# A change to a kernel

A Trainium2 kernel in raw Bass for eight cores. Each change is traced through the code before it is run; then its result is given, and at the end why.

## The inputs

From the reference program:

~~~python
kernel_name = 'mk_hybrid_d2_jaxref_1024_d737d4'
~~~

The reference program's inputs, by name, type and shape, before any split over the cores:

~~~text
L0_attn_a_x: float32 [8, 2048, 1024]
L0_attn_a_W_qkv: float32 [3072, 1024]
L0_attn_a_W_out: float32 [1024, 1024]
L0_attn_a_b_out: float32 [1024]
L0_attn_b_W_q: float32 [1024, 1024]
L0_attn_b_W_k: float32 [1024, 1024]
L0_attn_b_W_v: float32 [1024, 1024]
L0_attn_b_W_o: float32 [1024, 1024]
L0_attn_b_k_lod1: float32 [64, 2048]
L0_attn_b_v_lod1: float32 [64, 2048]
L0_attn_b_k_lod2: float32 [64, 2048]
L0_attn_b_v_lod2: float32 [64, 2048]
L0_ffn_w12: float32 [8, 2048, 1024]
L0_ffn_w3: float32 [8, 1024, 1024]
L0_ffn_shared_w1: float32 [4096, 1024]
L0_ffn_shared_w2: float32 [4096, 1024]
L0_ffn_shared_w3: float32 [1024, 4096]
L0_ffn_router_w: float32 [8, 1024]
L0_ffn_expert_bias: float32 [8]
L1_attn_a_W_DQ: float32 [1024, 32]
L1_attn_a_b_DQ: float32 [32]
L1_attn_a_W_UQ: float32 [32, 1024]
L1_attn_a_b_UQ: float32 [1024]
L1_attn_a_W_DKV: float32 [1024, 32]
L1_attn_a_b_DKV: float32 [32]
L1_attn_a_W_UK: float32 [32, 1024]
L1_attn_a_b_UK: float32 [1024]
L1_attn_a_W_UV: float32 [32, 1024]
L1_attn_a_b_UV: float32 [1024]
L1_attn_a_W_QR: float32 [32, 256]
L1_attn_a_b_QR: float32 [256]
L1_attn_a_W_KR: float32 [1024, 32]
L1_attn_a_b_KR: float32 [32]
L1_attn_a_W_O: float32 [1024, 1024]
L1_attn_a_b_O: float32 [1024]
L1_attn_b_Wq_w: float32 [1024, 1024]
L1_attn_b_Wq_b: float32 [1024]
L1_attn_b_Wk_w: float32 [1024, 1024]
L1_attn_b_Wk_b: float32 [1024]
L1_attn_b_Wv_w: float32 [1024, 1024]
L1_attn_b_Wv_b: float32 [1024]
L1_attn_b_Wo_w: float32 [1024, 1024]
L1_attn_b_Wo_b: float32 [1024]
L1_ffn_ln_gamma: float32 [1024]
L1_ffn_ln_beta: float32 [1024]
L1_ffn_mu: float32 [1024, 16, 16]
L1_ffn_scale: float32 [1]
L1_ffn_w1: float32 [16, 1024, 256]
L1_ffn_b1: float32 [16, 256]
L1_ffn_w2: float32 [16, 256, 1024]
L1_ffn_b2: float32 [16, 1024]
~~~

## The kernel

This version passes the check below. Parts that the changes do not touch are left out, as marked.

~~~python
import numpy as np
import ml_dtypes
from contextlib import ExitStack, contextmanager
import concourse.bass as bass
import concourse.mybir as mybir
from concourse.bass_utils import run_bass_kernel_spmd
F32 = mybir.dt.float32
BF16 = mybir.dt.bfloat16
AF = mybir.ActivationFunctionType
ALU = mybir.AluOpType
AX = mybir.AxisListType
BF = ml_dtypes.bfloat16
D = 1024
N = 2048
NT = N // 128
# ... lines 16 to 19 left out
MT = 39
ENGINES = ("tensor", "vector", "scalar", "gpsimd", "sync")
ALL_STEPS = ("l0a", "moe", "l0b", "moe", "l1a", "smoe", "l1b", "smoe")
def _f(a):
    return np.ascontiguousarray(np.asarray(a), dtype=np.float32)
# ... lines 25 to 27 left out
def prep_weights(I):
    W = {}
# ... lines 30 to 39 left out
    for u in range(4):
        for half in range(2):
            part = w12[:, 1024 * half + 256 * u:1024 * half + 256 * (u + 1), :]
            wu[u, :, :, :, 256 * half:256 * (half + 1)] = part.reshape(
                8, 256, 8, 128).transpose(0, 3, 2, 1)
    for v in range(2):
        part = w3[:, 512 * v:512 * (v + 1), :]
# ... lines 47 to 49 left out
    W["moe_sw12_p"] = _f(s12.reshape(2, 32, 128, 8, 128).transpose(1, 4, 3, 0, 2).reshape(
        32, 128, 8, 256))
    W["moe_sw3_p"] = _f(np.asarray(I["L0_ffn_shared_w3"]).T.reshape(
        8, 4, 128, 1024).transpose(0, 2, 1, 3))
    W["moe_router_p"] = _part(np.asarray(I["L0_ffn_router_w"]).T)
# ... lines 55 to 61 stand in the diff
    W["m_pcol"] = _f(np.stack([ar, 4096 * (1 - keep)], 1))
    W["moe_ebias_row"] = _f(np.asarray(I["L0_ffn_expert_bias"]).reshape(1, 8))
    for k in "qk":
        w = np.asarray(I["L0_attn_b_W_" + k]).T
        W[f"l0b_w{k}_p"] = _f(w.reshape(8, 128, 8, 128).transpose(2, 1, 0, 3))
    W["l0b_wv_p"] = _f(np.asarray(I["L0_attn_b_W_v"]).T.reshape(8, 128, 4, 256).transpose(
# ... lines 68 to 73 left out
    rr = np.arange(128)
# ... lines 75 to 146 left out
class P:
# ... lines 148 to 156 left out
    def sem(self, name):
        if name not in self.sems:
            self.sems[name] = self.es.enter_context(self.nc.semaphore(name))
            self.cnt[name] = 0
        return self.sems[name]
    def put(self, eng, fn, inc, wait):
        w = []
        for it in wait:
            if it is None:
                continue
            self.sem(it[0])
            if self.passed[eng].get(it[0], 0) >= it[1]:
                continue
            self.passed[eng][it[0]] = it[1]
            w = [x for x in w if x[0] != it[0]] + [it]
        tok = None
        if inc:
            self.sem(inc)
            self.cnt[inc] += 16 if inc.startswith("D") else 1
            tok = (inc, self.cnt[inc])
        self.q[eng].append((fn, inc, w))
        return tok
    def mm(self, fn, wait=(), inc=True):
        return self.put("tensor", fn, "pe" if inc else None, wait)
    def ve(self, fn, wait=()):
        return self.put("vector", fn, "dve", wait)
    def sc(self, fn, wait=()):
        return self.put("scalar", fn, "act", wait)
    def po(self, fn, wait=()):
        return self.put("gpsimd", fn, "gp", wait)
    def _emit(self, eng, fn, inc, wait):
# ... lines 188 to 193 left out
        return self.put(eng, fn, inc, w + list(wait or []))
    def t(self, fn, wait=None):
        return self._emit("tensor", fn, "pe", wait)
    def v(self, fn, wait=None):
        return self._emit("vector", fn, "dve", wait)
    def s(self, fn, wait=None):
        return self._emit("scalar", fn, "act", wait)
    def g(self, fn, wait=None):
        return self._emit("gpsimd", fn, "gp", wait)
    def dma(self, fn, wait=None, q="sync", sem=None):
        return self._emit(q, fn, sem or ("Dsy" if q == "sync" else "Dgp"), wait)
    def dwait(self, tok, eng=None):
# ... lines 206 to 214 left out
    def group(self, fns, wait=()):
        nn = len(fns)
        tok = None
        for i, fn in enumerate(fns):
            tok = self.mm(lambda e, fn=fn, i=i: fn(e, i == 0, i == nn - 1),
                          wait if i == 0 else (), inc=(i == nn - 1))
        return tok
# ... lines 222 to 259 left out
def _sbt(nc, name, shape, dt):
    _UNIQ[0] += 1
    return nc.sbuf_tensor(f"{name}_{_UNIQ[0]}", shape, dt)
# ... lines 263 to 265 left out
def make_ctx(nc, es, p, W, io_names):
    c = Ctx()
    c.nc, c.es, c.p, c.W = nc, es, p, W
    c.hbm = {}
    for name, arr in W.items():
        dt = BF16 if arr.dtype == BF else F32
        c.hbm[name] = nc.dram_tensor(name, list(arr.shape), dt, kind="ExternalInput").ap()
    for name, shape, kind in io_names:
        c.hbm[name] = nc.dram_tensor(name, shape, F32, kind=kind).ap()
# ... lines 275 to 281 left out
    c.ones_bf = sb("ones_bf", [128, 128], BF16)
# ... lines 283 to 285 left out
    c.tri = sb("tri", [128, 128], BF16)
# ... lines 287 to 293 left out
    tok = p.dma(lambda e: e.dma_start(
        out=c.tri[:], in_=c.hbm["mask_step"][:, STEP_OFF:STEP_OFF + 128]))
    for nm, dst in (("ident_bf", c.ident), ("ones_col_bf", c.ones_col_bf),
                    ("ones_row_bf", c.ones_row_bf)):
        tok = p.dma(lambda e, nm=nm, dst=dst: e.dma_start(out=dst[:], in_=c.hbm[nm]))
# ... lines 299 to 303 left out
        self.free = []
def ln_bufs(c, E, double=False, lend=None):
    L = Ctx()
    def new(name, n, d):
        return lend(n, d) if lend else E(_sbt(c.nc, name, [128, n], d))[:]
    L.nb = 2 if double else 4
    L.xb = [new(f"nxb{i}", 512, BF16) for i in range(L.nb)]
    L.sq = [new(f"nsq{i}", 512, BF16) for i in range(L.nb)]
    L.nx = 2 if double else 3
    L.xm = [new(f"nxm{i}", 512, F32) for i in range(L.nx)]
    L.mean = [new(f"nmean{i}", 512, F32) for i in range(2)]
    L.msq = new("nmsq", 512, F32)
    L.rs = new("nrs", 512, F32)
    L.double = double
    L.done = []
    return L
def ln_with(blocks, work, n):
    cur, due = iter(()), 0.0
    for nb in blocks:
        if nb is None:
            due += n / 8.0
            while due >= 1.0:
                next(cur, None)
                due -= 1.0
        else:
            for _ in cur:
                pass
            cur, due = work(nb), 0.0
    for _ in cur:
        pass
def ln_blocks(c, L, banks, ytok, gcol=None, bcol=None, gtok=()):
# ... lines 335 to 339 left out
        sl = slice(512 * nb, 512 * (nb + 1))
# ... lines 341 to 365 left out
        bsq.free = [var]
# ... lines 367 to 386 left out
    for _ in sums(0):
        yield None
    for nb in range(4):
        ahead = sums(nb + 1) if nb < 3 else iter(())
        ytok[nb] = []
        sl = slice(512 * nb, 512 * (nb + 1))
# ... lines 393 to 412 left out
        for _ in ahead:
            pass
        bsum.free = [ym]
        mean_f[nb % 2] = sb
        L.done = [sb, y, rs_t[nb], ym]
        yield nb
def load_wide(c, name, dst, col0, cols, sem, wait=()):
    src = c.hbm[name].rearrange("(i p) c -> p i c", p=128)
    tok = None
    for h in range(2):
        tok = c.p.put("gpsimd", lambda e, h=h: e.dma_start(
            out=dst[:, 4 * h:4 * h + 4, :], in_=src[:, 4 * h:4 * h + 4, col0:col0 + cols]),
            sem, wait)
# ... lines 426 to 428 left out
        self.banks = banks
# ... lines 430 to 442 left out
        b.free = free
# ... lines 444 to 447 left out
    def one(self, force=False):
# ... lines 449 to 471 left out
def emit_attn(c, cfg):
    p, nc = c.p, c.nc
    causal = cfg["causal"]
    scale = cfg["scale"]
    with scope(c) as ses:
        E = ses.enter_context
# ... lines 478 to 485 left out
        nb_t = E(_sbt(nc, "anbt", [128, 8], F32))
        nbias = [E(_sbt(nc, f"anb{i}", [128, 1], F32)) for i in range(2)]
        qa = [E(_sbt(nc, f"aqa{i}", [128, N], BF16)) for i in range(4)]
        ps = E(_pst(nc, "aps", [128, 8 * 512], F32))
        bank = [Bank(ps[:, 512 * i:512 * (i + 1)]) for i in range(8)]
# ... lines 491 to 498 left out
        def load_qk(pr, wait=()):
            w_t[pr] = [load_wide(c, cfg["w" + k], wqk[pr % 2][j], cfg[k + "off"] + 128 * pr,
                                 128, f"Dw{k}{pr % 2}", wait) for j, k in enumerate("qk")]
# ... lines 502 to 504 left out
        for j, nm in enumerate(("bq_col", "bk_col", "bout_col")):
# ... lines 506 to 510 left out
        ytok = {}
# ... lines 512 to 515 left out
        def nxt(banks):
            rot[0] += 1
            return banks[rot[0] % len(banks)]
# ... lines 519 to 533 left out
        def qk_block(pr, j, nb, b, wait=()):
# ... lines 535 to 544 left out
            if cfg.get("bq_col"):
                ev = p.ve(lambda e: e.tensor_scalar(
                    dst[:, sl], b.ap, bcols[:, 8 * j + pr:8 * j + pr + 1], s,
                    ALU.add, ALU.mult), [tok] + b_t + list(wait))
            else:
                ev = p.ve(lambda e: e.tensor_scalar_mul(dst[:, sl], b.ap, s),
                          [tok] + list(wait))
# ... lines 552 to 558 left out
        def square(pr, j, nb):
            src = (qa[pr] if j == 0 else kt_[pr % 2])[:, 512 * nb:512 * (nb + 1)]
            return p.ve(lambda e: e.tensor_mul(nb_sq[:], src, src),
                        [qk_t[(pr, j, nb)], nb_free[0]])
# ... lines 563 to 614 left out
        with scope(c) as les:
            L = ln_bufs(c, les.enter_context)
# ... lines 617 to 652 left out
        o_sb = E(_sbt(nc, "aosb", [128, 512], F32))
        s_sb = E(_sbt(nc, "assb", [128, 512], F32))
# ... lines 655 to 658 left out
        ob, sb_ = bank[4], bank[5]
        fl = Fill([bank[6], bank[7]])
        for _ in bound(0, n_last[0]):
# ... lines 662 to 699 left out
        fin = [None, None]
# ... lines 701 to 749 left out
        def weigh(t):
            pr, qb, kt, first, last = steps[t]
            if causal and kt >= 4 * qb:
                q0, pb, ex = lo(qb, kt), pt[t % 4], exps[t]
# ... lines 754 to 778 left out
def moe_hbm(c):
    nc = c.nc
# ... lines 781 to 787 stand in the diff
def moe_cast(c, n, wait=()):
    for _ in range(n):
# ... lines 790 to 793 left out
        rows = slice(128 * e8, 128 * e8 + 128)
        c.mw_t = c.p.put("gpsimd", lambda e, u=u, rows=rows: e.dma_start(
            out=c.mw[u][rows, :], in_=c.hbm["moe_u"][u, rows, :]), "Dmc", wait)
def emit_moe(c):
    p, nc = c.p, c.nc
    moe_cast(c, 48)
    off = bass.IndirectOffsetOnAxis
    with scope(c) as ses:
        E = ses.enter_context
        ring = [E(_sbt(nc, f"mrg{i}", [128, DC, 512], BF16)) for i in range(6)]
        sw12 = [E(_sbt(nc, f"msw{i}", [128, DC, 256], BF16)) for i in range(2)]
        sw3 = [E(_sbt(nc, f"msx{i}", [128, 4, 1024], BF16)) for i in range(2)]
# ... lines 806 to 819 stand in the diff
        def nxt(banks):
# ... lines 821 to 826 stand in the diff
                    out=sw12[k % 2][:], in_=c.hbm["moe_sw12_p"][k]), f"Dms{k % 2}", wait)
        def load_s3(u, wait=()):
# ... lines 829 to 832 left out
                    "Dmr", ())
        for k in range(2):
# ... lines 835 to 841 stand in the diff
        xe_free = [None]
        xe_t = {}
        x_add = {}
        ytok = {}
        sbk = [bank[0:3]]
        kk = [0]
        def shared12(u, cc, nb):
            k = 4 * u + cc
            w12 = sw12[k % 2]
            sl = slice(512 * nb, 512 * (nb + 1))
            b1, b2 = nxt(sbk[0]), nxt(sbk[0])
# ... lines 853 to 859 stand in the diff
            kk[0] += 1
            sv = p.sc(lambda e: e.activation(sil[r][:], b1.ap, AF.Silu), [m1, sil_free[r]])
            b1.free = [sv]
            xv = p.ve(lambda e: e.tensor_tensor(xe[cc][:, sl], b2.ap, sil[r][:], ALU.mult),
                      [m2, sv, xe_free[0]])
# ... lines 865 to 869 left out
        def shared():
            for u in range(8):
# ... lines 872 to 878 left out
                for nb in range(4):
                    sl = slice(512 * nb, 512 * (nb + 1))
                    for dc in range(DC):
                        b = nxt(sbk[0])
                        mm = p.group([lambda e, s0, s1, i=i, b=b, sl=sl, dc=dc, w3=w3: e.matmul(
# ... lines 884 to 889 stand in the diff
                        x_add[dc, nb] = ad
                        b.free = [ad]
# ... lines 892 to 894 left out
                load_s3(u + 2, [mm])
        sh = shared()
# ... lines 897 to 902 stand in the diff
            spare = [0]
            def lend(n, d):
# ... lines 905 to 909 left out
            L = ln_bufs(c, F, lend=lend)
            yst = [F(_sbt(nc, f"myst{i}", [128, 1024], BF16)) for i in range(2)]
            eb, iot, thr16, pcol = (f32("meb", [8]), f32("mio", [MT]), f32("mth", [NT]),
                                    f32("mpc", [2]))
# ... lines 914 to 934 stand in the diff
            def work(nb):
                yt = ytok[nb]
                for nt in range(4 * nb, 4 * nb + 4):
                    r_mm[0] = p.group([lambda e, s0, s1, i=i, nt=nt: e.matmul(
                        rb.ap[:, 8 * nt:8 * nt + 8], c.yT[i][:, 128 * nt:128 * (nt + 1)],
# ... lines 940 to 961 left out
            y_hbm = list(yst_t)
            c_t = []
            sbk[0] = bank[0:1] + bank[4:8]
            def choose():
                V = lambda fn, w=(): p.ve(fn, w)
                s1 = p.sc(lambda e: e.activation(
# ... lines 968 to 1031 left out
                b0 = V(lambda e: e.tensor_tensor(same[:, 1:MT], acc[:, 1:MT], acc[:, 0:MT - 1],
                                                 ALU.is_equal), [a, b0])
                b0 = V(lambda e: e.tensor_scalar(same[:], same[:], pcol[:, 1:2], None, ALU.mult),
                       [b0, cst])
                b0 = V(lambda e: e.scalar_tensor_tensor(same[:], acc[:], 128.0, same[:],
# ... lines 1037 to 1042 stand in the diff
                    cum[:], cum[:], st[:].unsqueeze(1).broadcast_to([128, NT, 8]), ALU.add), [a])
                a = V(lambda e: e.tensor_tensor(
                    cum[:].rearrange("p n x -> p (n x)"), cum[:].rearrange("p n x -> p (n x)"),
                    b1.ap[:, 0:128], ALU.add), [a])
                b1.free = [a]
                ca = a
# ... lines 1049 to 1116 stand in the diff
                b = nxt(bank)
                tv = b.ap.bitcast(BF16)
# ... lines 1119 to 1124 left out
                ev = p.ve(lambda e, tv=tv: e.tensor_copy(
# ... lines 1126 to 1134 left out
            for i in range(MT):
                for u in range(4):
# ... lines 1137 to 1141 left out
                    unit_free[k] = mm
                    load_unit(k + 6)
                    xt_free[i] = mm
                    r = u % 2
                    sv = p.sc(lambda e, r=r, b=b: e.activation(
# ... lines 1147 to 1153 stand in the diff
                    yield 8
                    if u == 1 and i + 1 < MT:
                        tok_turn(i + 1)
                        yield 2
                mm, ht_t[i] = turn(hg, hgT, hv, ht_free.get(i - 1))
# ... lines 1159 to 1177 left out
            r_done.extend(out_t + [unit_free[6 * MT - 1 - x] for x in range(6)])
        r_done = []
        gb = [[ring[a][:].rearrange("p i x -> p (i x)").bitcast(F32)[
# ... lines 1181 to 1201 stand in the diff
                both(nt + 1)
                for h in range(2):
                    b = nxt(bank)
# ... lines 1205 to 1223 left out
        share = (3072.0 - 640.0 - 480.0) / (MT * 54.0)
        for x in routed():
            n_rt += x
            while n_sh[0] - 640.0 < share * n_rt:
# ... lines 1228 to 1234 stand in the diff
        p.barall()
def emit_l0b(c):
    p, nc = c.p, c.nc
    SC = 1.0 / 8.0
    with scope(c) as ses:
        E = ses.enter_context
        qa = [E(_sbt(nc, f"bqa{i}", [128, N], BF16)) for i in range(8)]
# ... lines 1242 to 1258 left out
        nb_t = E(_sbt(nc, "bnbt", [128, 8], F32))
        nbias = [E(_sbt(nc, f"bnb{i}", [128, 2], F32)) for i in range(2)]
        ps = E(_pst(nc, "bps", [128, 8 * 512], F32))
        bank = [Bank(ps[:, 512 * i:512 * (i + 1)]) for i in range(8)]
        fb = [bank[2], bank[3]]
# ... lines 1264 to 1270 left out
        def load_qk(pr, wait=()):
# ... lines 1272 to 1274 left out
        def load_v(g, wait=()):
# ... lines 1276 to 1293 left out
        c_t = p.dma(lambda e: e.dma_start(out=eb2[:], in_=c.hbm["l0b_e128"]))
        ytok = {}
        rot = [0]
        def nxt(banks):
            rot[0] += 1
            return banks[rot[0] % len(banks)]
# ... lines 1300 to 1353 left out
        pair = [0]
        hs_free = [None]
        t1_free = [None]
        sq_free = [None]
# ... lines 1358 to 1460 left out
        first = project(0)
        with scope(c) as les:
            L = ln_bufs(c, les.enter_context)
# ... lines 1464 to 1481 left out
        o_sb = E(_sbt(nc, "bosb", [128, 512], F32))
        s_sb = E(_sbt(nc, "bssb", [128, 512], F32))
# ... lines 1484 to 1624 left out
        ob, sb_ = bank[4], bank[5]
        streams = []
        def add_stream(gen, first=False):
# ... lines 1628 to 1640 left out
        def one(force=False):
# ... lines 1642 to 1676 left out
        fin = [None]
# ... lines 1678 to 1707 left out
        def weigh(t):
# ... lines 1709 to 1716 left out
            elif kind == "edge":
                m, r, k = m_t[(pr, qb, j)]
                ex = p.ve(lambda e: e.scalar_tensor_tensor(
# ... lines 1720 to 1794 left out
def emit_l1a(c):
    p, nc = c.p, c.nc
    SC = float(1.0 / np.sqrt(160.0))
    with scope(c) as ses:
        E = ses.enter_context
        wc = E(_sbt(nc, "lwc", [128, DC, 96], BF16))
        bc = E(_sbt(nc, "lbc", [96, 1], F32))
        wuq = E(_sbt(nc, "lwuq", [33, 1024], BF16))
        wuk = E(_sbt(nc, "lwuk", [128, 8, 65], BF16))
        wqr = E(_sbt(nc, "lwqr", [33, 8, 65], BF16))
# ... lines 1805 to 1810 left out
        ka = E(_sbt(nc, "lka", [128, N], BF16))
        cq = E(_sbt(nc, "lcq", [33, N], BF16))
        vl = E(_sbt(nc, "lvl", [128, NT, 32], BF16))
        qc = [E(_sbt(nc, f"lqc{i}", [128, 512], BF16)) for i in range(2)]
        qa = [E(_sbt(nc, f"lqa{i}", [128, 4, 512], BF16)) for i in range(2)]
        pt = [E(_sbt(nc, f"lpt{i}", [128, 2, 512], BF16)) for i in range(4)]
        sqk = E(_sbt(nc, "lsqk", [65, 512], BF16))
        mxk = E(_sbt(nc, "lmxk", [128, 8], F32))
        mxq = E(_sbt(nc, "lmxq", [128, 8], F32))
        nbt = E(_sbt(nc, "lnbt", [128, 4], F32))
        nbias = [E(_sbt(nc, f"lnb{i}", [128, 1], F32)) for i in range(2)]
        o_sb = E(_sbt(nc, "losb", [128, 512], F32))
        s_sb = E(_sbt(nc, "lssb", [128, 512], F32))
        ol = [[E(_sbt(nc, f"lol{i}{j}", [128, 512], BF16)) for j in range(2)]
              for i in range(2)]
        ps = E(_pst(nc, "lps", [128, 8 * 512], F32))
        bank = [Bank(ps[:, 512 * i:512 * (i + 1)]) for i in range(8)]
        def cast_in(dst, name, sem):
            return p.put("gpsimd", lambda e: e.dma_start(out=dst, in_=c.hbm[name]), sem, ())
        wc_t = cast_in(wc[:], "l1a_wc", "Dl0")
        for d, n in ((wuq, "l1a_wuq_aug"), (wuk, "l1a_wuk_aug"), (wqr, "l1a_wqr_aug"),
                     (wuv, "l1a_wuvT"), (buv, "l1a_buv_col")):
            wq_t = cast_in(d[:], n, "Dl1")
# ... lines 1834 to 1836 left out
        z_t = p.po(lambda e: e.memset(ka[64:128, :], 0.0))
        for i in range(2):
            z_t = p.po(lambda e, i=i: e.memset(qa[i][64:128, :, :], 0.0))
        p.ve(lambda e: e.memset(ka[64:65, :], 1.0), [z_t])
        one_t = p.ve(lambda e: e.memset(cq[32:33, :], 1.0))
        rot = [0]
# ... lines 1843 to 1865 stand in the diff
                b = bank[nb % 2]
# ... lines 1867 to 1880 stand in the diff
                    tv = tb.ap.bitcast(BF16)[:, 0:32]
                    tr = p.mm(lambda e, tv=tv, kt=kt: e.transpose(
                        tv, ka[0:32, 128 * kt:128 * (kt + 1)], c.ident[0:32, 0:32]),
                        tb.free + [k_t[nb]])
# ... lines 1885 to 1941 stand in the diff
                    b = nxt(fb)
                    w = b.free + [wo_t, wq_t]
                    for j in range(4):
                        h = 4 * g + j
                        mm = p.mm(lambda e, h=h, j=j, h2=h2, b=b: e.matmul(
# ... lines 1947 to 1951 left out
                    ev = p.ve(lambda e, g=g, h2=h2, b=b: e.tensor_copy(
# ... lines 1953 to 1972 left out
        ol_free = {}
        def outproj(qb):
            sl = slice(512 * qb, 512 * (qb + 1))
            for oc in range(DC):
# ... lines 1977 to 1983 left out
                b.free = [p.ve(lambda e, oc=oc, b=b: e.scalar_tensor_tensor(
                    c.xT[oc][:, sl], b.ap, bout[:, oc:oc + 1], c.xT[oc][:, sl],
                    ALU.add, ALU.add), [mm])]
                ol_free[qb] = mm
                yield
        sps = [ps[:, 1024 * i:1024 * (i + 1)].rearrange("p (h x) -> p h x", h=2)
# ... lines 1990 to 1996 stand in the diff
            while n > 0 and fill:
                try:
                    next(fill[0])
# ... lines 2000 to 2005 left out
        fin = [None]
# ... lines 2007 to 2022 left out
        def av_step(t):
            u, kt = steps[t]
            first, last = kt == 0, kt == NT - 1
            for dst, b in ((0, ob), (1, sb_)):
                w = [exps[(t, 0)], exps[(t, 1)]] + v_t[-1:] + (b.free if first else [])
                for j in range(4):
                    pb = pt[(2 * t + j // 2) % 4]
                    lhs = vl[:, kt, :] if dst == 0 else c.ones_bf[:, 0:32]
                    mm = p.mm(lambda e, j=j, pb=pb, lhs=lhs, b=b: e.matmul(
                        b.ap[32 * j:32 * j + 32, :], lhs, pb[:, j % 2, :],
                        start=first, stop=last, tile_position=(0, 32 * j)),
                        w, inc=(dst == 1 and j == 3))
                    w = ()
            avs[t] = mm
# ... lines 2037 to 2047 stand in the diff
            u, kt = steps[t]
            if kt == 0 and u + 1 < 8:
                fill.append(prep(u + 1))
            if t == 0:
                fill.append(out_weights())
# ... lines 2053 to 2061 left out
def emit_smoe(c):
    p, nc = c.p, c.nc
    RING = 4
    with scope(c) as ses:
        E = ses.enter_context
# ... lines 2067 to 2077 left out
        mt = E(_sbt(nc, "smt", [128, NT], F32))
        zt = E(_sbt(nc, "szt", [128, NT], F32))
# ... lines 2080 to 2084 left out
        bank = [Bank(ps[:, 512 * i:512 * (i + 1)]) for i in range(8)]
# ... lines 2086 to 2101 left out
        def load_four(q, wait=()):
# ... lines 2103 to 2111 left out
        for nm, dst in (("sm_gamma_col", gcol[:]), ("sm_beta_col", bcol[:]),
                        ("sm_b1_p", b1[:])):
# ... lines 2114 to 2116 left out
        one_t = p.ve(lambda e: e.memset(one1[:], 1.0))
        rot = [0]
        def nxt(banks):
            rot[0] += 1
            return banks[rot[0] % len(banks)]
        work = bank[4:6]
        tsp = bank[6:8]
        with scope(c) as les:
            L = ln_bufs(c, les.enter_context, double=True)
# ... lines 2126 to 2370 left out
        for nb in range(4):
# ... lines 2372 to 2417 left out
        for nb in range(4):
# ... lines 2419 to 2436 left out
    _ = (inputs["L0_attn_b_v_lod1"], inputs["L0_attn_b_k_lod2"],
         inputs["L0_attn_b_v_lod2"])
    W = prep_weights(inputs)
# ... lines 2440 to 2450 left out
~~~

## The check

Each version is built for the chip and then run in the instruction-level simulator with its race detector on. The run must end, and the outputs must be finite and agree with the reference within bounds. A version can fail by a data race, a semaphore race, a deadlock, NaN or inf, wrong values, a read of memory that it has not written, or a refusal by the build. The simulator fills memory that was never written with NaN and refuses most reads of bytes that still belong to an earlier tile.

## Change 1, to the kernel above

~~~diff
--- before.py
+++ after.py
@@ -55,7 +55,7 @@
     ar = np.arange(128)
     W["m_ltri"] = (ar[:, None] < ar[None, :]).astype(BF)
     W["m_idf"] = np.eye(128, dtype=np.float32)
-    W["m_tokid"] = _f(ar[:, None] + 128 * np.arange(16)[None, :])
+    W["m_iop"] = _f(np.tile(ar, (128, 1)))
     W["m_iota"] = _f(np.tile(np.arange(MT), (128, 1)))
     W["m_thr"] = _f(np.tile(128 * np.arange(16), (128, 1)))
     keep = ar % 8 == ar // 16
@@ -781,7 +781,6 @@
     dt = lambda n, s, d: nc.dram_tensor(n, s, d, kind="Internal").ap()
     c.mw = [dt(f"mwbf{u}", [1024, 4096], BF16) for u in range(6)]
     c.ytok = dt("mytok", [N, 1024], BF16)
-    c.slots = dt("mslots", [MT * 128, 2], F32)
     c.mout = dt("mout", [MT * 128, 1024], F32)
     c.mw_n = 0
     c.mw_t = None
@@ -806,14 +805,12 @@
         rsl = E(_sbt(nc, "mrs", [128, DC, 8], BF16))
         tri = E(_sbt(nc, "mtri", [128, 128], BF16))
         idf = E(_sbt(nc, "midf", [128, 128], F32))
-        tokid = E(_sbt(nc, "mtid", [128, NT], F32))
-        slt = E(_sbt(nc, "mslt", [128, MT, 2], F32))
+        slt = E(_sbt(nc, "mslt", [128, MT], F32))
         xe = [E(_sbt(nc, f"mxe{i}", [128, N], BF16)) for i in range(4)]
         sil = [E(_sbt(nc, f"msil{i}", [128, 512], F32)) for i in range(2)]
         tokx = E(_sbt(nc, "mtokx", [128, MT], mybir.dt.uint32))
         widx = E(_sbt(nc, "mwidx", [128, MT], mybir.dt.uint32))
         posu = [E(_sbt(nc, f"mposu{i}", [128, NT], mybir.dt.uint32)) for i in range(2)]
-        pair = E(_sbt(nc, "mpair", [128, 2, NT, 2], F32))
         ps = E(_pst(nc, "mps", [128, 8 * 512], F32))
         bank = [Bank(ps[:, 512 * i:512 * (i + 1)]) for i in range(8)]
         rot = [0]
@@ -821,6 +818,7 @@
             rot[0] += 1
             return banks[rot[0] % len(banks)]
         s12_t, s3_t = {}, {}
+        last_mm = [None]
         def load_s12(k, wait=()):
             if k < 32:
                 s12_t[k] = p.put("gpsimd", lambda e: e.dma_start(
@@ -835,7 +833,7 @@
             load_s12(k)
         load_s3(0)
         load_s3(1)
-        for nm, dst in (("m_ltri", tri), ("m_idf", idf), ("m_tokid", tokid)):
+        for nm, dst in (("m_ltri", tri), ("m_idf", idf)):
             cst = p.put("sync", lambda e, nm=nm, dst=dst: e.dma_start(
                 out=dst[:], in_=c.hbm[nm]), "Dmq", ())
         sil_free = [None, None]
@@ -853,7 +851,7 @@
             m1 = p.group([lambda e, s0, s1, i=i: e.matmul(
                 b1.ap, w12[:, i, 0:128], c.yT[i][:, sl], start=s0, stop=s1)
                 for i in range(DC)], b1.free + [s12_t[k], ytok[nb][-1]])
-            m2 = p.group([lambda e, s0, s1, i=i: e.matmul(
+            last_mm[0] = m2 = p.group([lambda e, s0, s1, i=i: e.matmul(
                 b2.ap, w12[:, i, 128:256], c.yT[i][:, sl], start=s0, stop=s1)
                 for i in range(DC)], b2.free)
             r = kk[0] % 2
@@ -884,6 +882,7 @@
                             b.ap, w3[:, i, 128 * dc:128 * (dc + 1)], xe[i][:, sl],
                             start=s0, stop=s1) for i in range(4)],
                             b.free + [s3_t[u], xe_t[nb]])
+                        last_mm[0] = mm
                         ad = p.ve(lambda e, b=b, sl=sl, dc=dc: e.tensor_tensor(
                             c.xT[dc][:, sl], c.xT[dc][:, sl], b.ap, ALU.add),
                             [mm, x_add.get((dc, nb))])
@@ -897,6 +896,24 @@
         n_sh = [0.0]
         def go():
             n_sh[0] += next(sh, 0)
+        last_row = []
+        unit_t = {}
+        unit_free = {}
+        def load_unit(k, wait=()):
+            if k >= 6 * MT:
+                return
+            i, u = k // 6, k % 6
+            def fetch(e):
+                if not last_row:
+                    last_row.append(e.to_reg(1023))
+                return e.indirect_dma_start(
+                    ring[u][:].rearrange("p i x -> p (i x)"), None, c.mw[u],
+                    off(ap=widx[:, i:i + 1], axis=0), bounds_check=last_row[0],
+                    oob_is_err=False)
+            unit_t[k] = p.put("gpsimd", fetch, f"Dmu{u}",
+                              [unit_free.get(k - 6), c.mw_t] + list(wait))
+        tx_t = []
+        wi_ = []
         with scope(c) as les:
             F = les.enter_context
             f32 = lambda n, s: F(_sbt(nc, n, [128] + s, F32))
@@ -914,21 +931,21 @@
             same = f32("msame", [MT])
             sc, sl_, m8, gt, eq, pre, mk, pm, i0, i1, cum, tot = (
                 f32(f"mt{i}", [NT, 8]) for i in range(12))
-            room, q0 = f32("mrm", [NT]), f32("mq0", [NT])
+            room = f32("mrm", [NT])
+            pos, wgt, lo, tl, rk = ([f32(f"m{n}{k}", [NT]) for k in range(2)]
+                                    for n in ("pos", "wgt", "lo", "tl", "rk"))
+            part = [[F(_sbt(nc, f"mpt{k}{x}", [128, NT], BF16)) for x in range(3)]
+                    for k in range(2)]
+            iop, sum_ = f32("miop", [128]), f32("msum", [MT])
             cmp = f32("mcmp", [8, NT])
             ne, nt8, st = f32("mne", [8]), f32("mnt", [8]), f32("mst", [8])
             acc = f32("macc", [MT])
-            zero = f32("mzero", [2 * MT])
             mkb = F(_sbt(nc, "mmkb", [128, NT, 8], BF16))
             p.put("sync", lambda e: e.dma_start(
                 out=eb[:], in_=c.hbm["moe_ebias_row"].broadcast_to([128, 8])), "Dmq", ())
-            for nm, dst in (("m_iota", iot), ("m_thr", thr16), ("m_pcol", pcol)):
+            for nm, dst in (("m_iota", iot), ("m_thr", thr16), ("m_pcol", pcol), ("m_iop", iop)):
                 cst = p.put("sync", lambda e, nm=nm, dst=dst: e.dma_start(
                     out=dst[:], in_=c.hbm[nm]), "Dmq", ())
-            zt = p.po(lambda e: e.memset(zero[:], 0.0))
-            z_t = p.put("sync", lambda e: e.dma_start(
-                out=c.slots.rearrange("(p i) two -> p (i two)", p=128), in_=zero[:]),
-                "Dmz", [zt])
             yst_t = [None, None]
             rb = bank[3]
             r_mm = [None]
@@ -1037,6 +1054,7 @@
                                                         ALU.mult, ALU.add), [b0])
                 wi_t = V(lambda e: e.tensor_scalar(widx[:], same[:], pcol[:, 0:1], None, ALU.add),
                          [b0])
+                wi_.append(wi_t)
                 yield
                 a = V(lambda e: e.tensor_scalar_mul(st[:], st[:], 128.0), [wi_t])
                 a = V(lambda e: e.tensor_tensor(
@@ -1049,68 +1067,101 @@
                 for k, ik in ((0, i0), (1, i1)):
                     a = V(lambda e, ik=ik: e.tensor_tensor(pm[:], ik[:], cum[:], ALU.mult),
                           [ca, it, a])
-                    a = V(lambda e: e.tensor_reduce(q0[:], pm[:], AX.X, ALU.add), [a])
-                    pu = V(lambda e, k=k: e.tensor_copy(posu[k][:], q0[:]), [a])
-                    a = V(lambda e, ik=ik: e.tensor_tensor(pm[:], ik[:], sc[:], ALU.mult), [pu])
-                    a = V(lambda e, k=k: e.tensor_reduce(pair[:, k, :, 1], pm[:], AX.X, ALU.add),
-                          [a])
-                    a = V(lambda e, k=k: e.tensor_copy(pair[:, k, :, 0], tokid[:]), [a])
+                    a = V(lambda e, k=k: e.tensor_reduce(pos[k][:], pm[:], AX.X, ALU.add), [a])
+                    pt_.append(a)
+                    V(lambda e, k=k: e.tensor_copy(posu[k][:], pos[k][:]), [a])
+                    a = V(lambda e, ik=ik: e.tensor_tensor(pm[:], ik[:], sc[:], ALU.mult), [a])
+                    a = V(lambda e, k=k: e.tensor_reduce(wgt[k][:], pm[:], AX.X, ALU.add), [a])
+                    wt_.append(a)
                 yield
-                c_t.extend([a, s1, wi_t])
+                for k in range(2):
+                    one, rhs, val = hot[k], col[k], cols[k]
+                    a = V(lambda e, k=k: e.tensor_scalar(
+                        lo[k][:], pos[k][:], 1.0 / 128.0, -127.0 / 256.0, ALU.mult, ALU.add),
+                        [pt_[k]])
+                    a = V(lambda e, k=k: e.tensor_scalar_add(lo[k][:], lo[k][:], 12582912.0), [a])
+                    ti = V(lambda e, k=k: e.tensor_scalar_add(tl[k][:], lo[k][:], -12582912.0), [a])
+                    rr = V(lambda e, k=k: e.scalar_tensor_tensor(
+                        rk[k][:], tl[k][:], -128.0, pos[k][:], ALU.mult, ALU.add), [ti])
+                    o1 = V(lambda e, k=k, val=val: e.tensor_tensor(
+                        val, iot[:].unsqueeze(1).broadcast_to([128, NT, MT]),
+                        tl[k][:].unsqueeze(2).broadcast_to([128, NT, MT]), ALU.is_equal), [ti, cst])
+                    V(lambda e, k=k, one=one: e.tensor_tensor(
+                        one, iop[:].unsqueeze(1).broadcast_to([128, NT, 128]),
+                        rk[k][:].unsqueeze(2).broadcast_to([128, NT, 128]), ALU.is_equal), [rr])
+                    yield
+                    s0 = p.sc(lambda e, val=val, rhs=rhs: e.activation(
+                        rhs[:, :, 0, :], val, AF.Identity, scale=pcol[:, 0:1]), [o1])
+                    h0 = V(lambda e, k=k: e.tensor_copy(part[k][0][:], wgt[k][:]), [wt_[k]])
+                    h1 = V(lambda e, k=k: e.tensor_tensor(
+                        lo[k][:], wgt[k][:], part[k][0][:], ALU.subtract), [h0, ti])
+                    h2 = V(lambda e, k=k: e.tensor_copy(part[k][1][:], lo[k][:]), [h1])
+                    h3 = V(lambda e, k=k: e.tensor_tensor(
+                        lo[k][:], lo[k][:], part[k][1][:], ALU.subtract), [h2])
+                    h4 = V(lambda e, k=k: e.tensor_copy(part[k][2][:], lo[k][:]), [h3])
+                    for x, src in enumerate([thr16] + part[k]):
+                        a = V(lambda e, x=x, src=src, val=val, rhs=rhs: e.tensor_tensor(
+                            rhs[:, :, 1 + x, :], val,
+                            src[:].unsqueeze(2).broadcast_to([128, NT, MT]), ALU.mult),
+                            [o1, h4, cst])
+                        if x % 2:
+                            yield
+                    for nt in range(NT):
+                        mm = p.mm(lambda e, k=k, nt=nt, one=one, rhs=rhs: e.matmul(
+                            rb.ap[:, 0:5 * MT], one[:, nt, :],
+                            rhs[:, nt, :, :].rearrange("p x i -> p (x i)"),
+                            start=(k == 0 and nt == 0), stop=(k == 1 and nt == NT - 1)),
+                            rb.free + [a, s0] if nt == 0 else (), inc=(nt == NT - 1))
+                    yield
+                c_t.extend([mm, s1, wi_t])
+                a = V(lambda e: e.tensor_copy(sum_[:], rb.ap[:, 0:MT]), [mm])
+                a = V(lambda e: e.tensor_tensor(sum_[:], sum_[:], rb.ap[:, MT:2 * MT], ALU.add), [a])
+                tx_t.append(V(lambda e: e.tensor_copy(tokx[:], sum_[:]), [a]))
+                a = V(lambda e: e.tensor_copy(slt[:], rb.ap[:, 2 * MT:3 * MT]))
+                for x in (3, 4):
+                    a = V(lambda e, x=x: e.tensor_tensor(
+                        slt[:], slt[:], rb.ap[:, x * MT:(x + 1) * MT], ALU.add), [a])
+                rb.free = [a]
+                c_t.append(a)
+            pt_, wt_ = [], []
+            flat = [ring[r][:].rearrange("p i x -> p (i x)") for r in (3, 4, 5)]
+            hot = [flat[2][:, 2048 * k:2048 * (k + 1)].rearrange("p (n x) -> p n x", n=NT)
+                   for k in range(2)]
+            col = [flat[k][:, 0:5 * NT * MT].rearrange("p (n x i) -> p n x i", n=NT, x=5)
+                   for k in range(2)]
+            cols = [flat[k][:, 3200:3200 + NT * MT].rearrange("p (n i) -> p n i", n=NT)
+                    for k in range(2)]
+            loaded = False
             for _ in choose():
+                if wi_ and not loaded:
+                    loaded = True
+                    for k in range(3):
+                        load_unit(k, wi_ + L.done)
                 go()
-            a, s1, wi_t = c_t
+            sl_mm, s1, wi_t, sl_t = c_t
             sbk[0] = bank
-            for k in range(2):
-                for nt in range(NT):
-                    sc_t = p.put("gpsimd", lambda e, k=k, nt=nt: e.indirect_dma_start(
-                        c.slots, off(ap=posu[k][:, nt:nt + 1], axis=0), pair[:, k, nt, :], None),
-                        "Dmw", [a, z_t])
-            sl_t = p.put("sync", lambda e: e.dma_start(
-                out=slt[:], in_=c.slots.rearrange("(i p) two -> p i two", p=128)), "Dmv", [sc_t])
-            done0 = L.done + [a, s1] + y_hbm
+            done0 = L.done + [sl_t, tx_t[0], s1] + y_hbm
         xg = E(_sbt(nc, "mxg", [128, 1024], BF16))
         xgT = [E(_sbt(nc, f"mxt{i}", [128, DC, 128], BF16)) for i in range(2)]
         hg = E(_sbt(nc, "mhg", [128, 1024], BF16))
         hgT = E(_sbt(nc, "mht", [128, DC, 128], BF16))
         silr = [E(_sbt(nc, f"msir{i}", [128, 256], F32)) for i in range(2)]
         o = E(_sbt(nc, "mo", [128, 1024], F32))
-        last_row = []
-        unit_t = {}
-        unit_free = {}
         xg_t = {}
         xg_free = {}
-        uk = [0]
-        def load_unit(k):
-            if k >= 6 * MT:
-                return
-            i, u = k // 6, k % 6
-            def fetch(e):
-                if not last_row:
-                    last_row.append(e.to_reg(1023))
-                return e.indirect_dma_start(
-                    ring[u][:].rearrange("p i x -> p (i x)"), None, c.mw[u],
-                    off(ap=widx[:, i:i + 1], axis=0), bounds_check=last_row[0],
-                    oob_is_err=False)
-            unit_t[k] = p.put("gpsimd", fetch, f"Dmu{u}",
-                               [unit_free.get(k - 6), wi_t, c.mw_t] + (done0 if i == 0 else []))
         def load_tok(i):
             if i >= MT:
                 return
             xg_t[i] = p.put("gpsimd", lambda e: e.indirect_dma_start(
                 xg[:], None, c.ytok, off(ap=tokx[:, i:i + 1], axis=0)),
                 "Dmg", [xg_free.get(i - 1), tx_t[0]] + done0)
-        tx_t = []
         def routed():
             xt_t, xt_free, hg_t, hg_free, ht_t, ht_free, o_t = {}, {}, {}, {}, {}, {}, {}
             si_free = [None, None]
             out_t = [None]
-            for k in range(6):
-                load_unit(k)
-            while n_sh[0] < 450:
-                go()
-            tx_t.append(p.ve(lambda e: e.tensor_copy(tokx[:], slt[:, :, 0]), [sl_t]))
             load_tok(0)
+            for k in range(3, 6):
+                load_unit(k, [sl_mm, wi_t])
             while n_sh[0] < 640:
                 go()
             def turn(src, dst, wait, wfree):
@@ -1147,7 +1198,7 @@
                         silr[r][:], b.ap[:, 0:256], AF.Silu), [mm, si_free[r]] + done0)
                     hv = p.ve(lambda e, r=r, b=b, i=i, u=u: e.scalar_tensor_tensor(
                         hg[:, 256 * u:256 * (u + 1)], b.ap[:, 256:512],
-                        slt[:, i, 1:2], silr[r][:], ALU.mult, ALU.mult),
+                        slt[:, i:i + 1], silr[r][:], ALU.mult, ALU.mult),
                         [sv, hg_free.get(i - 1)] + done0)
                     b.free = [hv]
                     si_free[r] = hv
@@ -1181,21 +1232,21 @@
             :, 1024 * k:1024 * (k + 1)] for k in range(2)] for a in range(6)]
         def collect():
             g_free, g_t = {}, {}
-            def fetch(nt):
+            def fetch(nt, wait=()):
                 if nt < NT:
                     for k in range(2):
                         g_t[nt] = p.put("gpsimd", lambda e, k=k: e.indirect_dma_start(
                             gb[nt % 6][k], None, c.mout,
                             off(ap=posu[k][:, nt:nt + 1], axis=0)), f"Dmk{nt % 6}",
-                            r_done + [g_free.get(nt - 6)])
+                            r_done + [g_free.get(nt - 6)] + list(wait))
             sm = {}
             def both(nt):
                 if nt < NT:
                     g0, g1 = gb[nt % 6]
                     sm[nt] = p.ve(lambda e: e.tensor_tensor(g0, g0, g1, ALU.add), [g_t[nt]])
             for nt in range(6):
-                fetch(nt)
-            yield 0
+                fetch(nt, [last_mm[0]])
+                yield 0
             both(0)
             for nt in range(NT):
                 a = nt % 6
@@ -1228,7 +1279,7 @@
                 go()
         n0 = n_sh[0]
         for k, x in enumerate(collect()):
-            while n_sh[0] - n0 < 64.0 + 26.0 * k and n_sh[0] < 3072:
+            while n_sh[0] - n0 < 14.0 + (14.0 * k if k < 6 else 26.0 * k - 72.0) and n_sh[0] < 3072:
                 go()
         for _ in sh:
             pass
@@ -1843,23 +1894,75 @@
         def nxt(banks):
             rot[0] += 1
             return banks[rot[0] % len(banks)]
-        fb = [bank[6], bank[7]]
+        fb = [bank[2], bank[3]]
         sq_free = [None]
-        def norm_max(src, rows, out, banks, wait):
-            sq = p.ve(lambda e: e.tensor_mul(sqk[0:rows, :], src, src), wait + [sq_free[0]])
+        def norm_max(rows, out, banks, sq, src=sqk):
             b = nxt(banks)
-            mm = p.mm(lambda e: e.matmul(b.ap, c.ones_bf[0:rows, :], sqk[0:rows, :],
+            mm = p.mm(lambda e: e.matmul(b.ap, c.ones_bf[0:rows, :], src[0:rows, :],
                                          start=True, stop=True), b.free + [sq])
-            sq_free[0] = mm
             m = p.ve(lambda e: e.tensor_reduce(out, b.ap, AX.X, ALU.max), [mm])
             b.free = [m]
-            return m
+            return mm, m
         k_t = {}
         q_t = {}
         km_t = []
         v_t = []
+        qa_t = {}
+        nb_t = {}
+        qc_free = [None, None]
+        s_done = {}
+        e_done = {}
+        def prep(u):
+            qb, g = u // 2, u % 2
+            sl = slice(512 * qb, 512 * (qb + 1))
+            qd = qa[u % 2]
+            qv, sq, mt = {}, {}, None
+            for op, j in (("q", 0), ("q", 1), ("r", 0), ("q", 2), ("n", 0), ("r", 1), ("q", 3),
+                          ("n", 1), ("r", 2), ("n", 2), ("r", 3), ("n", 3)):
+                h = 4 * g + j
+                r = j % 2
+                if op == "n":
+                    sq_free[0], mt = norm_max(
+                        65, mxq[:, 4 * (u % 2) + j:4 * (u % 2) + j + 1], fb, sq[j])
+                    yield
+                    continue
+                b = nxt(fb)
+                if op == "q":
+                    mm = p.mm(lambda e, h=h, b=b: e.matmul(
+                        b.ap, wuq[0:33, 128 * h:128 * (h + 1)], cq[0:33, sl],
+                        start=True, stop=True), b.free + [q_t[qb], one_t, wq_t])
+                    qv[j] = p.ve(lambda e, b=b, r=r: e.tensor_copy(qc[r][:], b.ap),
+                                 [mm, qc_free[r]])
+                    b.free = [qv[j]]
+                else:
+                    p.mm(lambda e, h=h, b=b: e.matmul(
+                        b.ap[0:65, :], wqr[0:33, h, :], cq[0:33, sl], start=True, stop=False),
+                        b.free, inc=False)
+                    mm = p.mm(lambda e, h=h, b=b, r=r: e.matmul(
+                        b.ap[0:65, :], wuk[:, h, :], qc[r][:], start=False, stop=True), [qv[j]])
+                    qc_free[r] = mm
+                    ev = p.ve(lambda e, b=b, j=j: e.tensor_scalar_mul(
+                        qd[0:65, j, :], b.ap[0:65, :], SC), [mm, s_done.get(u - 2)])
+                    b.free = [ev]
+                    sq[j] = p.ve(lambda e, j=j: e.tensor_mul(
+                        sqk[:], qd[0:65, j, :], qd[0:65, j, :]), [ev, sq_free[0]])
+                yield
+            qa_t[u] = ev
+            m1 = p.ve(lambda e: e.tensor_reduce(nbt[:, 0:1], mxq[:, 4 * (u % 2):4 * (u % 2) + 4],
+                                                AX.X, ALU.max), [mt])
+            m2 = p.ve(lambda e: e.tensor_mul(nbt[:, 1:2], nbt[:, 0:1], mxk[:, 4:5]),
+                      [m1, km_t[-1]])
+            l1 = p.sc(lambda e: e.activation(nbt[:, 2:3], nbt[:, 1:2], AF.Ln), [m2])
+            l2 = p.sc(lambda e: e.activation(nbt[:, 3:4], nbt[:, 2:3], AF.Exp, scale=0.5), [l1])
+            nb_t[u] = p.ve(lambda e: e.tensor_scalar(
+                nbias[u % 2][:], nbt[:, 3:4], -1.0, -2.0, ALU.mult, ALU.add),
+                [l2, e_done.get(u - 2)])
+            yield
+        first = prep(0)
         with scope(c) as les:
             L = ln_bufs(c, les.enter_context)
+            kk2 = les.enter_context(_sbt(nc, "lkk", [65, 512], BF16))
+            kk_free = [None]
             ytok = {}
             def latents(nb):
                 sl = slice(512 * nb, 512 * (nb + 1))
@@ -1867,14 +1970,17 @@
                 tok = p.group([lambda e, st, sp, i=i: e.matmul(
                     b.ap[0:96, :], wc[:, i, :], c.yT[i][:, sl], start=st, stop=sp)
                     for i in range(DC)], b.free + [ytok[nb][-1], wc_t])
-                k_t[nb] = p.ve(lambda e: e.tensor_scalar(
-                    ka[0:64, sl], b.ap[0:64, :], bc[0:64, 0:1], None, ALU.add),
+                k_t[nb] = p.sc(lambda e: e.activation(
+                    ka[0:64, sl], b.ap[0:64, :], AF.Identity, bias=bc[0:64, 0:1]),
                     [tok, bc_t, one_t])
-                q_t[nb] = p.ve(lambda e: e.tensor_scalar(
-                    cq[0:32, sl], b.ap[64:96, :], bc[64:96, 0:1], None, ALU.add), [tok])
+                q_t[nb] = p.sc(lambda e: e.activation(
+                    cq[0:32, sl], b.ap[64:96, :], AF.Identity, bias=bc[64:96, 0:1]), [tok])
                 b.free = [q_t[nb]]
-                km_t.append(norm_max(ka[0:65, sl], 65, mxk[:, nb:nb + 1],
-                                     [bank[2], bank[3]], [k_t[nb]]))
+                sq = p.sc(lambda e: e.activation(kk2[:], ka[0:65, sl], AF.Square),
+                          [k_t[nb], kk_free[0]])
+                yield
+                kk_free[0], m = norm_max(65, mxk[:, nb:nb + 1], [bank[2], bank[3]], sq, kk2)
+                km_t.append(m)
                 for j in range(4):
                     kt = 4 * nb + j
                     tb = bank[2 + j % 2]
@@ -1885,57 +1991,17 @@
                     v_t.append(p.ve(lambda e, tv=tv, kt=kt: e.tensor_copy(vl[:, kt, :], tv),
                                     [tr]))
                     tb.free = [v_t[-1]]
+                    yield
             def work(nb):
-                latents(nb)
-                yield
-            ln_with(ln_blocks(c, L, [(bank[4], bank[5]), (bank[6], bank[7])], ytok), work, 1)
-        km = p.ve(lambda e: e.tensor_reduce(mxk[:, 4:5], mxk[:, 0:4], AX.X, ALU.max),
-                  km_t[-1:])
-        qa_t = {}
-        nb_t = {}
-        qc_free = [None, None]
-        s_done = {}
-        e_done = {}
-        def prep(u):
-            qb, g = u // 2, u % 2
-            sl = slice(512 * qb, 512 * (qb + 1))
-            qd = qa[u % 2]
-            mt = None
-            for j in range(4):
-                h = 4 * g + j
-                b = nxt(fb)
-                r = j % 2
-                mm = p.mm(lambda e, h=h, b=b: e.matmul(
-                    b.ap, wuq[0:33, 128 * h:128 * (h + 1)], cq[0:33, sl],
-                    start=True, stop=True), b.free + [q_t[qb], one_t, wq_t])
-                qv = p.ve(lambda e, b=b, r=r: e.tensor_copy(qc[r][:], b.ap),
-                          [mm, qc_free[r]])
-                b.free = [qv]
-                yield
-                b = nxt(fb)
-                p.mm(lambda e, h=h, b=b: e.matmul(
-                    b.ap[0:65, :], wqr[0:33, h, :], cq[0:33, sl], start=True, stop=False),
-                    b.free, inc=False)
-                mm = p.mm(lambda e, h=h, b=b, r=r: e.matmul(
-                    b.ap[0:65, :], wuk[:, h, :], qc[r][:], start=False, stop=True), [qv])
-                qc_free[r] = mm
-                ev = p.ve(lambda e, b=b, j=j: e.tensor_scalar_mul(
-                    qd[0:65, j, :], b.ap[0:65, :], SC), [mm, s_done.get(u - 2)])
-                b.free = [ev]
-                yield
-                mt = norm_max(qd[0:65, j, :], 65, mxq[:, 4 * (u % 2) + j:4 * (u % 2) + j + 1],
-                              fb, [ev])
-                yield
-            qa_t[u] = ev
-            m1 = p.ve(lambda e: e.tensor_reduce(nbt[:, 0:1], mxq[:, 4 * (u % 2):4 * (u % 2) + 4],
-                                                AX.X, ALU.max), [mt])
-            m2 = p.ve(lambda e: e.tensor_mul(nbt[:, 1:2], nbt[:, 0:1], mxk[:, 4:5]), [m1, km])
-            l1 = p.sc(lambda e: e.activation(nbt[:, 2:3], nbt[:, 1:2], AF.Ln), [m2])
-            l2 = p.sc(lambda e: e.activation(nbt[:, 3:4], nbt[:, 2:3], AF.Exp, scale=0.5), [l1])
-            nb_t[u] = p.ve(lambda e: e.tensor_scalar(
-                nbias[u % 2][:], nbt[:, 3:4], -1.0, -2.0, ALU.mult, ALU.add),
-                [l2, e_done.get(u - 2)])
-            yield
+                yield from latents(nb)
+                if nb:
+                    for _ in range(4):
+                        next(first, None)
+                        yield
+            ln_with(ln_blocks(c, L, [(bank[4], bank[5]), (bank[6], bank[7])], ytok), work, 8)
+        km_t.append(p.ve(lambda e: e.tensor_reduce(mxk[:, 4:5], mxk[:, 0:4], AX.X, ALU.max),
+                         km_t[-1:]))
+        fb[:] = bank[6:8]
         def out_weights():
             for g in range(2):
                 for h2 in range(2):
@@ -1990,7 +2056,7 @@
                for i in range(2)]
         s_free = [bank[0].free + bank[1].free, bank[2].free + bank[3].free]
         ob, sb_ = bank[4], bank[5]
-        for _ in prep(0):
+        for _ in first:
             pass
         fill = []
         def run_fill(n):
@@ -2037,11 +2103,11 @@
             if last:
                 qb, g = u // 2, u % 2
                 c1 = p.ve(lambda e: e.tensor_copy(o_sb[:], ob.ap), [mm, fin[0]])
-                c2 = p.ve(lambda e: e.tensor_copy(s_sb[:], sb_.ap), [mm])
+                c2 = p.sc(lambda e: e.activation(s_sb[:], sb_.ap, AF.Ln), [mm, fin[0]])
                 ob.free, sb_.free = [c1], [c2]
-                rc = p.ve(lambda e: e.reciprocal(s_sb[:], s_sb[:]), [c2])
+                rc = p.sc(lambda e: e.activation(s_sb[:], s_sb[:], AF.Exp, scale=-1.0), [c2])
                 fin[0] = ol_t[(qb, g)] = p.ve(lambda e: e.tensor_mul(
-                    ol[qb % 2][g][:], o_sb[:], s_sb[:]), [rc, ol_free.get(qb - 2)])
+                    ol[qb % 2][g][:], o_sb[:], s_sb[:]), [c1, rc, ol_free.get(qb - 2)])
                 if g == 1:
                     fill.append(outproj(qb))
         for t in range(len(steps)):
~~~

### Trace

1. The hunks in order.
 - Weights: `m_tokid` becomes `m_iop`, a 128x128 tile of 0..127.
 - `moe_hbm`: DRAM `c.slots` goes.
 - Buffers: `tokid` and `pair` go; `slt` becomes [128, MT].
 - `last_mm` is recorded in `shared12` and `shared`.
 - `load_unit`, `unit_t`, `unit_free` move up and gain `wait`.
 - The scope gains `pos, wgt, lo, tl, rk, part, iop, sum_` and loses `zero`, `q0`.
 - `choose` builds the slot table by one-hot matmuls into `rb` (bank 3), with operands in ring[3], ring[4], ring[5]; units 0-2 load early.
 - `routed` loads units 3-5; `slt[:, i:i + 1]` is the scalar.
 - `collect` waits on `last_mm` and yields per fetch.
 - `emit_l1a`: `prep` moves up and is reordered, `fb` is banks 2-3 and later 6-7, latents go to ACT, `kk2` is new, and the reciprocal becomes Ln/Exp.

2. Do the views fit? A ring slot is 8*512 = 4096 bf16 per partition. `hot` takes 2*2048 = 4096 of ring[5]. `col` takes 5*16*39 = 3120, and `cols` starts at 3200 and ends at 3824. They are disjoint and inside the slot. The output row is 195 fp32 = 780 bytes, within one 2 KiB bank.

3. Is the arithmetic exact? For pos = 128t + r, `lo` is t + r/128 - 127/256. At r = 0 this is t - 0.496, at r = 127 it is t + 0.496. Adding 12582912.0 rounds to t in both, and `tl`, `rk` give t and r. Column group 0 holds p (at most 127) and group 1 holds 128*nt (at most 1920), both exact in bf16. Groups 2-4 hold a three-part bf16 split of the weight. Output row r, column i sums one nonzero term per occupied slot. An empty slot gives token 0 with weight 0, as the old zero fill did.

4. Accumulation in `rb`: `start=(k == 0 and nt == 0)` clears once, and all 32 matmuls write the same 195 columns. Could another group clear bank 3 between? During `choose`, `sbk[0] = bank[0:1] + bank[4:8]` keeps shared work off it, and `sbk[0] = bank` comes only after the loop, with `rb.free = [a]` set. The other PSUM uses inside `choose` are partly left out; the printed one is `b1`, handled before these matmuls begin.

5. Ordering inside the new block. `o1` waits `ti, cst`; `rk` follows `ti`; `one` waits `rr`, with `iop` already covered because `cst` is reassigned after `iop`'s load on the same counter. `s0` on ACT waits `o1`, which also orders the `pcol` load. `h1` waits `h0, ti` before overwriting `lo`; h2, h3, h4 chain. The products wait `o1, h4, cst`. The first matmul of each k waits `a` and `s0`; `a` is a later DVE count than the `one` write. Each same-engine read after write printed carries a token, which matters because the Trainium skill's Vector page says the drain does not make such a read safe.

6. The tail: `sum_` copy waits `mm`, the add waits the copy, `tokx` waits the add. The `slt` copy has no wait of its own, but DVE has already passed `mm`. Its two adds chain on `a`. `c_t` receives three items and then one, and four names unpack it. The dropped token of the `posu` copy: DVE counts run in order, and Pool passes `sl_t`, a later count, before `collect`.

7. Early loads into ring[0..2]: is anything still using those bytes? Layer-norm buffers through `lend` total 8 KiB + 6 KiB + 4 KiB + 4 KiB = 22 KiB, which fits three 8 KiB slots; the body of `lend` is left out. The loads wait `wi_ + L.done`, and `L.done` is the final block's tokens, so normalisation is finished. `choose` writes ring 3-5 only. If lent bytes lay there, the routing data already depends on the last normalised block. Units 3-5 wait `sl_mm`, the last reader of ring 3-5, which itself follows `s0` and the products.

8. Could the Pool queue lock? The early loads wait on `wi_t`, `L.done` and `c.mw_t`, all tokens issued earlier in program order. `fetch(nt, [last_mm[0]])` likewise waits for a matmul already queued. No wait names something that is emitted later behind it. The removed `z_t` and `sc_t` leave no printed waiter. For the freed scope, `done0` still holds `sl_t`, `tx_t[0]`, `s1`, `y_hbm`, and `sl_t` follows PE and ACT through `mm`.

9. `collect`: fetches 0..5 each yield, then `both(0)`. The threshold is 14 + 14k up to k = 5 (84) and 14 + 156 - 72 = 98 at k = 6, so it rises steadily, and `n_sh[0] < 3072` bounds it. In step 7's terms the gather buffers overlay the ring, and `r_done` still guards them.

10. `emit_l1a`, `prep` order q0 q1 r0 q2 n0 r1 q3 n1 r2 n2 r3 n3. `qc[0]`: q0 writes, r0 reads, q2 waits `qc_free[0]`, r2 reads. `qc[1]` goes q1, r1, q3, r3. `sqk`: r0 writes, n0 reads and sets `sq_free[0]`, then r1 writes under that wait; the same holds for 2 and 3. No square is overwritten before its norm.

11. Does `prep(0)` reach `km_t[-1]` too early? `work` advances `first` four times for nb = 1, 2, 3, so 12 times, and `ln_with` drains each. There are exactly 12 op yields, so the twelfth call stops after n3. The code using `km_t[-1]` runs in `for _ in first`, after the final reduce into `mxk[:, 4:5]` has been appended. `q_t[0]` exists, since latents(0) ran before nb = 1.

12. Banks in that phase: layer norm uses 4-7, latents use 0-1, norms, transposes and `prep` share 2-3. Each use of banks 0-3 takes `b.free` and sets it before a yield. `fb[:] = bank[6:8]` mutates the list that `prep` reads, and the remaining part of `first` uses no bank, so `s_free` is complete when taken.

13. ACT latents: `k_t` waits `one_t`, so row 64 of `ka` is written before the Square of 65 rows. Square waits `k_t` and `kk_free[0]`. `b.free = [q_t[nb]]` follows `k_t` on ACT's FIFO. The input at partitions 64-95 with bias at 64-95 writing 0-31 is quadrant aligned. ACT reads PSUM and writes SBUF, which is legal.

14. Softmax tail: `c2` waits `mm` and `fin[0]`, the last reader of `s_sb`; `rc` waits `c2`; the product waits `c1, rc`. ACT reads bank 5 while DVE reads bank 4, so there is no bank collision. exp(-ln s) is 1/s for a positive sum.

15. Space: the `les` scope in the MoE grows by about 1.1 KiB, smaller than the 16 KiB allocated after it closes only if the scope stays below that; its printed parts come to roughly 13 KiB. `kk2` adds 1 KiB in l1a. Totals cannot be formed.

16. Weighing: nothing printed fails. The riskiest new access is the early load into ring[0..2], closed by `load_unit(k, wi_ + L.done)`; next is `km_t[-1]`, closed by the 12-call count. Residual doubt sits in left-out lines that might still name `q0` or `uk`, and in `lend`. The version is expected to pass.

Verdict before the run: it passes the check (chance of passing: 83 in 100).

### Result

The version passed the check.

## Why change 1 passed

A near version failed with a data race:

~~~text
RaceCondition: Single-core race (core 0)
WRITE(lsqk_298) without proper synchronization with prior op WRITE(lsqk_298) which is DVE instruction #3664, but this WRITE is only synchronized with DVE instructions through #3662.
Prior Instruction I-30979 : DVE TensorTensor wait:S[dve]>=3663 out=[dt.bfloat16@lsqk_298_set:[[512, 65], [1, 512]]] in=[dt.bfloat16@lqa0_292_set:[[2048, 65], [1, 512]], dt.bfloat16@lqa0_292_set:[[2048, 65], [1, 512]]] op=AluOpType.mult  update:S[dve]++1
[cut]
~~~

From that version to this one:

~~~diff
--- before.py
+++ after.py
@@ -1897,18 +1897,11 @@
         fb = [bank[2], bank[3]]
         sq_free = [None]
-        def square(src, rows, wait, engine):
-            if engine == "scalar":
-                return p.sc(lambda e: e.activation(sqk[0:rows, :], src, AF.Square),
-                            wait + [sq_free[0]])
-            return p.ve(lambda e: e.tensor_mul(sqk[0:rows, :], src, src),
-                        wait + [sq_free[0]])
-        def norm_max(rows, out, banks, sq):
+        def norm_max(rows, out, banks, sq, src=sqk):
             b = nxt(banks)
-            mm = p.mm(lambda e: e.matmul(b.ap, c.ones_bf[0:rows, :], sqk[0:rows, :],
+            mm = p.mm(lambda e: e.matmul(b.ap, c.ones_bf[0:rows, :], src[0:rows, :],
                                          start=True, stop=True), b.free + [sq])
-            sq_free[0] = mm
             m = p.ve(lambda e: e.tensor_reduce(out, b.ap, AX.X, ALU.max), [mm])
             b.free = [m]
-            return m
+            return mm, m
         k_t = {}
         q_t = {}
@@ -1930,5 +1923,6 @@
                 r = j % 2
                 if op == "n":
-                    mt = norm_max(65, mxq[:, 4 * (u % 2) + j:4 * (u % 2) + j + 1], fb, sq[j])
+                    sq_free[0], mt = norm_max(
+                        65, mxq[:, 4 * (u % 2) + j:4 * (u % 2) + j + 1], fb, sq[j])
                     yield
                     continue
@@ -1951,5 +1945,6 @@
                         qd[0:65, j, :], b.ap[0:65, :], SC), [mm, s_done.get(u - 2)])
                     b.free = [ev]
-                    sq[j] = square(qd[0:65, j, :], 65, [ev], "vector")
+                    sq[j] = p.ve(lambda e, j=j: e.tensor_mul(
+                        sqk[:], qd[0:65, j, :], qd[0:65, j, :]), [ev, sq_free[0]])
                 yield
             qa_t[u] = ev
@@ -1967,4 +1962,6 @@
         with scope(c) as les:
             L = ln_bufs(c, les.enter_context)
+            kk2 = les.enter_context(_sbt(nc, "lkk", [65, 512], BF16))
+            kk_free = [None]
             ytok = {}
             def latents(nb):
@@ -1980,7 +1977,9 @@
                     cq[0:32, sl], b.ap[64:96, :], AF.Identity, bias=bc[64:96, 0:1]), [tok])
                 b.free = [q_t[nb]]
-                sq = square(ka[0:65, sl], 65, [k_t[nb]], "scalar")
+                sq = p.sc(lambda e: e.activation(kk2[:], ka[0:65, sl], AF.Square),
+                          [k_t[nb], kk_free[0]])
                 yield
-                km_t.append(norm_max(65, mxk[:, nb:nb + 1], [bank[2], bank[3]], sq))
+                kk_free[0], m = norm_max(65, mxk[:, nb:nb + 1], [bank[2], bank[3]], sq, kk2)
+                km_t.append(m)
                 for j in range(4):
                     kt = 4 * nb + j
~~~

The change is most delicate where the first `prep(0)` unit now runs interleaved with the latents of `emit_l1a`. `work(nb)` takes four trips of `first` after each of blocks 1 to 3. After block 1 those are q0, q1, r0 and q2. So r0 has squared head 0 into `sqk`, but n0, the matmul that reads it, has not been issued when `latents(2)` starts.

The near version let both sides use `sqk` and one `sq_free`, which only `norm_max` set. The ACT Square of `latents(2)` therefore waited for `k_t[nb]` and an older norm, with nothing ordering it after r0's multiply. The message fits: two writes of `lsqk_298`, the earlier a DVE multiply of `lqa0_292` by itself, with DVE ordered only through #3662 and not #3664. The later writer is not named; by the code it is likely that ACT Square.

This version gives the latents `kk2` and `kk_free`, so `sqk` is written only by `prep`. There r0, n0, r1, n1, r2, n2, r3, n3 alternate, and each multiply waits for the last norm through `[ev, sq_free[0]]`. The rule, from the code: a buffer's free token protects only if its reader is issued before the next writer.

On a chip. No chip run of this version is shown, and a pass in the simulator leaves that open.

The trace in hindsight. The forecast was right. Step 10 decided it, with `sqk` written only by `prep`: its order of q, r and n trips shows that no square in `sqk` is overwritten before its norm, and step 13 gives the wait on `kk_free[0]`. The recount agrees: four trips in three blocks make 12, and `prep` has 12 operation yields. The trace never asked what would follow if the latents shared `sqk`; step 16 ranked the ring loads and `km_t[-1]` first, so the weak place was covered without being named. Steps 4 and 7 rested partly on left-out lines (`choose`, `lend`), and step 15 on totals that cannot be formed. The pass settles, for the simulator, the doubts over `q0`, `uk`, `lend` and space.

To carry over. When a generator is newly interleaved with other work, list which trips fall between a shared scratch buffer's write and its reader; if the other side writes the same scratch there, a free token set only by the reader does not order the two.
